# A change to a kernel

A Trainium2 kernel in Tile for eight cores. Each change is traced through the code before it is run; then its result is given, and at the end why.

## The inputs

From the reference program:

~~~python
kernel_name = 'mk_prb_d1_jaxref_r2_8f5741'
~~~

The reference program's inputs, by name, type and shape, before any split over the cores:

~~~text
L0_attn_x: bfloat16 [2, 4096, 512]
L0_attn_qkv_weight: bfloat16 [1536, 512]
L0_attn_proj_weight: bfloat16 [512, 512]
L0_attn_proj_bias: bfloat16 [512]
L0_ffn_enc_w: bfloat16 [512, 1024]
L0_ffn_enc_b: bfloat16 [1024]
L0_ffn_s2c_w: bfloat16 [1024, 64]
L0_ffn_s2c_b: bfloat16 [64]
L0_ffn_r_w1: bfloat16 [64, 64]
L0_ffn_r_b1: bfloat16 [64]
L0_ffn_r_w2: bfloat16 [64, 8]
L0_ffn_r_b2: bfloat16 [8]
L0_ffn_e_w1: bfloat16 [8, 64, 512]
L0_ffn_e_b1: bfloat16 [8, 512]
L0_ffn_e_w2: bfloat16 [8, 512, 64]
L0_ffn_e_b2: bfloat16 [8, 64]
L0_ffn_c2s_w: bfloat16 [64, 1024]
L0_ffn_c2s_b: bfloat16 [1024]
L0_ffn_dec_w: bfloat16 [1024, 512]
L0_ffn_dec_b: bfloat16 [512]
L0_ffn_ln_g: bfloat16 [512]
L0_ffn_ln_b: bfloat16 [512]
~~~

## The kernel

This version passes the check below.

~~~python
import concourse.bass as bass
from concourse import mybir
from concourse.replica_groups import get_cc_xor_peer_info
AF = mybir.ActivationFunctionType
ALU = mybir.AluOpType
AX = mybir.AxisListType
ET = mybir.EngineType
BF = mybir.dt.bfloat16
F32 = mybir.dt.float32
U32 = mybir.dt.uint32
P = 128
NT = 8
CH = 512
NCH = 2
TPC = CH // P
def input_shard_spec():
    return {"L0_attn_x": ("core_a", ("core_b", "hbm"), None)}
def kernel(tc, ins, outs):
    nc = tc.nc
    out = outs[0]
    x = ins["L0_attn_x"]
    groups = [list(range(8))]
    with tc.sbuf_pool(name="const", bufs=1) as cp, \
         tc.sbuf_pool(name="act", bufs=1) as ap, \
         tc.sbuf_pool(name="work", bufs=2) as wk, \
         tc.psum_pool(name="ps", bufs=1) as pp:
        NB = {"a": 5, "b": 3}
        def psum(tag, dtype=F32, n=512):
            return pp.tile([P, n], dtype, name="ps_" + tag, tag=tag, bufs=NB[tag])
        xt = x[:, :, :].rearrange("b (t p) c -> p (b t) c", p=P)
        x_sb = ap.tile([P, NT, 512], BF, name="x_sb")
        qkvw = ins["L0_attn_qkv_weight"][:, :].rearrange("(t p) c -> p t c", p=P)
        wn = wk.tile([P, 16, 512], BF, name="wn", tag="big", bufs=1)
        projw = ins["L0_attn_proj_weight"][:, :].rearrange("(t p) c -> p t c", p=P)
        enc_w = cp.tile([P, 4, 1024], BF, name="enc_w")
        dec_w = cp.tile([P, 8, 512], BF, name="dec_w")
        ew1 = cp.tile([P, 4, 512], BF, name="ew1")
        ew2 = cp.tile([P, 8, 4, 64], BF, name="ew2")
        s2cw = cp.tile([P, 8, 2, 64], BF, name="s2cw")
        c2sw = cp.tile([P, 1024], BF, name="c2sw")
        rw1 = cp.tile([P, P], BF, name="rw1")
        rw2 = cp.tile([P, 8], BF, name="rw2")
        brow = cp.tile([P, P], BF, name="brow")
        decb = cp.tile([P, 512], BF, name="decb")
        eb2 = cp.tile([P, 512], BF, name="eb2")
        g_bc = cp.tile([P, 512], BF, name="g_bc")
        pb_bc = cp.tile([P, 512], BF, name="pb_bc")
        lb_bc = cp.tile([P, 512], BF, name="lb_bc")
        nc.vector.memset(brow[:], 0.0)
        nc.vector.memset(rw1[:], 0.0)
        nc.vector.memset(rw2[:], 0.0)
        ident = cp.tile([P, P], BF, name="ident")
        nc.gpsimd.memset(ident[:], 1.0)
        nc.gpsimd.affine_select(out=ident[:], in_=ident[:], compare_op=ALU.is_equal, fill=0.0,
                                base=0, pattern=[[-1, P]], channel_multiplier=1)
        mhalf = cp.tile([P, 8], F32, name="mhalf")
        nc.gpsimd.memset(mhalf[:], -0.5)
        sy, sc, gp = nc.sync, nc.scalar, nc.gpsimd
        browe = cp.tile([P, P], BF, name="browe")
        encd = ins["L0_ffn_enc_w"][:, :].rearrange("(k p) h -> p k h", p=P)
        sy.dma_start(out=x_sb[:, 0:2, :], in_=xt[:, 0:2, :])
        sc.dma_start(out=x_sb[:, 2:4, :], in_=xt[:, 2:4, :])
        sy.dma_start(out=enc_w[:, :, 0:512], in_=encd[:, :, 0:512])
        sc.dma_start(out=enc_w[:, :, 512:1024], in_=encd[:, :, 512:1024])
        sy.dma_start(out=browe[0:8, :], in_=ins["L0_ffn_enc_b"][:].rearrange("(k p) -> k p", p=P))
        sy.dma_start(out=x_sb[:, 4:8, :], in_=xt[:, 4:8, :])
        sc.dma_start(out=wn[:, 4:8, :], in_=qkvw[:, 4:8, :])
        sc.dma_start(out=wn[:, 8:12, :], in_=qkvw[:, 8:12, :])
        warm = cp.tile([P, 1], F32, name="warm")
        nc.vector.memset(warm[:], 0.0)
        nc.scalar.activation(warm[:], warm[:], AF.Sigmoid)
        gp.dma_start(out=brow[0:32, :], in_=ins["L0_ffn_e_b1"][:, :].rearrange("e (k p) -> (e k) p", p=P))
        gp.dma_start(out=brow[40:48, :], in_=ins["L0_ffn_c2s_b"][:].rearrange("(k p) -> k p", p=P))
        s2cb = ins["L0_ffn_s2c_b"][:].unsqueeze(0)
        gp.dma_start(out=brow[48:49, 0:64], in_=s2cb)
        gp.dma_start(out=brow[48:49, 64:128], in_=s2cb)
        gp.dma_start(out=brow[49:50, 0:64], in_=ins["L0_ffn_r_b1"][:].unsqueeze(0))
        s2c_d = ins["L0_ffn_s2c_w"][:, :].rearrange("(k p) d -> p k d", p=P)
        sy.dma_start(out=s2cw[:, :, 0, :], in_=s2c_d)
        sy.dma_start(out=wn[:, 0:4, :], in_=qkvw[:, 0:4, :])
        sy.dma_start(out=wn[:, 12:16, :], in_=projw)
        sy.dma_start(out=rw1[0:64, 0:64], in_=ins["L0_ffn_r_w1"][:, :])
        sy.dma_start(out=rw2[0:64, :], in_=ins["L0_ffn_r_w2"][:, :])
        sy.dma_start(out=rw2[64:65, :], in_=ins["L0_ffn_r_b2"][:].unsqueeze(0))
        for a in range(2):
            sy.dma_start(out=ew1[a * 64:(a + 1) * 64, :, :],
                         in_=ins["L0_ffn_e_w1"][:, :, :].rearrange("(a b) d h -> b d a h", b=2)[a])
        sy.dma_start(out=ew2[:], in_=ins["L0_ffn_e_w2"][:, :, :].rearrange("e (k p) d -> p e k d", p=P))
        sy.dma_start(out=eb2[:], in_=ins["L0_ffn_e_b2"][:, :].flatten().partition_broadcast(P))
        sy.dma_start(out=c2sw[0:64, :], in_=ins["L0_ffn_c2s_w"][:, :])
        sy.dma_start(out=c2sw[64:128, :], in_=ins["L0_ffn_c2s_w"][:, :])
        sy.dma_start(out=dec_w[:], in_=ins["L0_ffn_dec_w"][:, :].rearrange("(k p) c -> p k c", p=P))
        sy.dma_start(out=decb[:], in_=ins["L0_ffn_dec_b"][:].partition_broadcast(P))
        sy.dma_start(out=pb_bc[:], in_=ins["L0_attn_proj_bias"][:].partition_broadcast(P))
        sy.dma_start(out=lb_bc[:], in_=ins["L0_ffn_ln_b"][:].partition_broadcast(P))
        sy.dma_start(out=g_bc[:], in_=ins["L0_ffn_ln_g"][:].partition_broadcast(P))
        def rstd_of(dst, var, n):
            nc.vector.tensor_scalar(out=dst, in0=var, scalar1=1e-5, scalar2=None, op0=ALU.add)
            return nc.gpsimd.tensor_tensor(out=dst, in0=dst, in1=mhalf[:, 0:n], op=ALU.pow)
        wT = cp.tile([P, 4, 2048], BF, name="wT")
        def wtrans(j, eng):
            for kt2 in range(2):
                ps = psum("b", BF, 1024)
                for a in range(2):
                    for o in range(4):
                        nc.tensor.transpose(ps[:, (a * 4 + o) * P:(a * 4 + o + 1) * P],
                                            wn[:, j * 4 + o, (kt2 * 2 + a) * P:(kt2 * 2 + a + 1) * P], ident[:])
                dst = wT[:, kt2 * 2:kt2 * 2 + 2, j * 512:(j + 1) * 512]
                src = ps[:].rearrange("p (a o) -> p a o", a=2)
                if eng == "v":
                    nc.vector.tensor_copy(dst, src)
                else:
                    nc.scalar.copy(dst, src)
        xnT = ap.tile([P, 4, NT * P], BF, name="xnT")
        mv = ap.tile([P, NT, 2], F32, name="mv")
        rstd = ap.tile([P, NT], F32, name="rstd")
        def ln_stats(t0):
            for t in (t0, t0 + 1):
                st = wk.tile([P, 6], F32, name="st")
                nc.vector.bn_stats(st[:], x_sb[:, t, :])
                nc.vector.bn_aggr(mv[:, t, :], st[:])
            return rstd_of(rstd[:, t0:t0 + 2], mv[:, t0:t0 + 2, 1], 2)
        def ln_norm(t, tag):
            xn = wk.tile([P, 512], BF, name="xn", bufs=2)
            nc.vector.tensor_scalar(out=xn[:], in0=x_sb[:, t, :], scalar1=mv[:, t, 0:1],
                                    scalar2=rstd[:, t:t + 1], op0=ALU.subtract, op1=ALU.mult)
            ps = psum(tag, BF, 512)
            for k in range(4):
                nc.tensor.transpose(ps[:, k * P:(k + 1) * P], xn[:, k * P:(k + 1) * P], ident[:])
            return ps
        def ln_copy(t, ps, eng):
            cpy = nc.scalar.copy if eng == "s" else nc.vector.tensor_copy
            cpy(xnT[:, :, t * P:(t + 1) * P], ps[:].rearrange("p (k n) -> p k n", k=4))
        def warm_pe(n):
            ps = psum("b")
            for _ in range(n):
                nc.tensor.matmul(ps[:, 0:P], lhsT=ident[:], rhs=ident[:], start=True, stop=True)
        k_sb = wk.tile([P, NT, 512], BF, name="k_sb", tag="r8")
        v_sb = wk.tile([P, NT, 4, 129], BF, name="v_sb", tag="r8")
        def kv(t):
            for which in range(2):
                ps = psum("b")
                for k in range(4):
                    nc.tensor.matmul(ps[:], lhsT=xnT[:, k, t * P:(t + 1) * P],
                                     rhs=wT[:, k, 512 * (which + 1):512 * (which + 2)],
                                     start=(k == 0), stop=(k == 3))
                if which == 0:
                    nc.scalar.activation(k_sb[:, t, :], ps[:], AF.Relu)
                else:
                    nc.vector.tensor_scalar_max(v_sb[:, t, :, 0:128], ps[:].rearrange("p (g n) -> p g n", g=4), 0.0)
        avg = cp.tile([P, P], BF, name="avg")
        mask = cp.tile([P, 8], F32, name="mask")
        iota = cp.tile([P, 8], F32, name="iota")
        def consts():
            nc.gpsimd.memset(avg[:], 1.0 / 128.0)
            nc.gpsimd.memset(mask[:], 1.0)
            nc.gpsimd.affine_select(out=mask[:], in_=mask[:], compare_op=ALU.is_ge, fill=0.0,
                                    base=0, pattern=[[-16, 8]], channel_multiplier=1)
            nc.gpsimd.affine_select(out=mask[:], in_=mask[:], compare_op=ALU.is_ge, fill=0.0,
                                    base=15, pattern=[[16, 8]], channel_multiplier=-1)
            for e in range(8):
                nc.gpsimd.memset(iota[:, e:e + 1], float(e))
            nc.gpsimd.memset(v_sb[:, :, :, 128:129], 1.0)
        bias = cp.tile([P, 64], F32, name="bias")
        biase = cp.tile([P, 8], F32, name="biase")
        with tc.manual_schedule(engines={ET.DVE, ET.PE, ET.Activation}):
            ln_stats(0)
            ln_stats(2)
            warm_pe(34)
            pss = [ln_norm(t, "a") for t in (0, 1)]
            ln_copy(0, pss[0], "s")
            pss += [ln_norm(t, "a") for t in (2, 3)]
            ln_copy(1, pss[1], "s")
            psb = psum("b", BF, 128)
            nc.tensor.transpose(psb[:, 0:8], browe[0:8, :], ident[0:8, 0:8])
            ln_copy(2, pss[2], "v")
            nc.vector.tensor_copy(biase[:], psb[:, 0:8])
            ln_copy(3, pss[3], "s")
            sp0 = wk.tile([P, 8, CH], BF, name="spk", tag="r8")
            pse = [psum("a") for _ in range(4)]
            for hf in range(2):
                for m in range(4):
                    for k in range(4):
                        nc.tensor.matmul(pse[m][:, hf * 256:(hf + 1) * 256], lhsT=enc_w[:, k, m * P:(m + 1) * P],
                                         rhs=xnT[:, k, hf * 256:(hf + 1) * 256], start=(k == 0), stop=(k == 3))
            for m in range(4):
                nc.scalar.activation(sp0[:, m, :], pse[m][:], AF.Sigmoid, bias=biase[:, m:m + 1])
            ln_stats(4)
            last_pow = ln_stats(6)
            for t in range(4, NT):
                ln_copy(t, ln_norm(t, "b"), "v")
        def bias_rest():
            psb = psum("b", BF, 128)
            nc.tensor.transpose(psb[:], brow[:], ident[:])
            nc.vector.tensor_copy(bias[:], psb[:, 0:64])
            nc.vector.memset(bias[64:65, 49:50], 1.0)
            nc.gpsimd.tensor_copy(s2cw[:, :, 1, :], s2cw[:, :, 0, :])
        vk_my = ap.tile([P, 4, 17], F32, name="vk_my")
        vk_all = ap.tile([P, 8, 68], F32, name="vk_all")
        out_all = ap.tile([P, NT, 7, 512], BF, name="out_all")
        def vk_partial():
            for g2 in range(2):
                ps = psum("b")
                for gi in range(2):
                    g = g2 * 2 + gi
                    for t in range(NT):
                        nc.tensor.matmul(ps[:, gi * 129:(gi + 1) * 129], lhsT=k_sb[:, t, g * P:(g + 1) * P],
                                         rhs=v_sb[:, t, g, :], start=(t == 0), stop=(t == NT - 1))
                for gi in range(2):
                    g = g2 * 2 + gi
                    tmp = wk.tile([P, 8, 16], F32, name="vktmp", bufs=1)
                    nc.vector.tensor_tensor(out=tmp[:], in0=ps[:, gi * 129:gi * 129 + 128].rearrange("p (h e) -> p h e", h=8),
                                            in1=mask[:].unsqueeze(2).to_broadcast([P, 8, 16]), op=ALU.mult)
                    nc.vector.tensor_reduce(out=vk_my[:, g, 0:16], in_=tmp[:].rearrange("p h e -> p e h"), axis=AX.X, op=ALU.add)
                    nc.vector.tensor_copy(vk_my[:, g, 16:17], ps[:, gi * 129 + 128:gi * 129 + 129])
        VKB = ap.tile([P, 4, 8, 16], BF, name="VKB")
        KSB = ap.tile([P, 4, 8], BF, name="KSB")
        def vk_sum():
            base = (nc.vector.partition_id() // 4) * 4
            vks = ap.tile([P, 4, 17], F32, name="vks")
            nc.vector.tensor_reduce(out=vks[:].rearrange("p a b -> p (a b)"),
                                    in_=vk_all[:, bass.ds(base, 4), :].rearrange("p r f -> p f r"),
                                    axis=AX.X, op=ALU.add)
            for g in range(4):
                nc.vector.tensor_tensor(out=VKB[:, g, :, :], in0=vks[:, g, 0:16].unsqueeze(1).to_broadcast([P, 8, 16]),
                                        in1=mask[:].unsqueeze(2).to_broadcast([P, 8, 16]), op=ALU.mult)
                nc.vector.tensor_scalar_mul(KSB[:, g, :], mask[:], vks[:, g, 16:17])
        qTs = {}
        def q_proj(c):
            qTs[c] = qT = wk.tile([P, 4, CH], BF, name="qT")
            for m in range(4):
                ps = psum("b")
                for k in range(4):
                    nc.tensor.matmul(ps[:], lhsT=wT[:, k, m * P:(m + 1) * P], rhs=xnT[:, k, c * CH:(c + 1) * CH],
                                     start=(k == 0), stop=(k == 3))
                nc.scalar.activation(qT[:, m, :], ps[:], AF.Relu)
        def enc(c, sp, ms):
            for m in ms:
                ps = psum("a")
                for k in range(4):
                    nc.tensor.matmul(ps[:], lhsT=enc_w[:, k, m * P:(m + 1) * P], rhs=xnT[:, k, c * CH:(c + 1) * CH],
                                     start=(k == 0), stop=(k == 3))
                nc.scalar.activation(sp[:, m, :], ps[:], AF.Sigmoid, bias=biase[:, m:m + 1])
            return sp
        def s2c(c, sp):
            ps = psum("a")
            for k in range(8):
                nc.tensor.matmul(ps[:], lhsT=s2cw[:, k, :, :], rhs=sp[:, k, :], start=(k == 0), stop=(k == 7))
            cont = wk.tile([P, CH], BF, name="cont", bufs=1)
            nc.vector.tensor_scalar_add(cont[:], ps[:], bias[:, 48:49])
            return cont
        def router(c, cont):
            ps = psum("a")
            nc.tensor.matmul(ps[:], lhsT=rw1[:], rhs=cont[:], start=True, stop=True)
            rh = wk.tile([P, CH], BF, name="rh", bufs=1)
            nc.vector.tensor_scalar(out=rh[:], in0=ps[:], scalar1=bias[:, 49:50], scalar2=0.0, op0=ALU.add, op1=ALU.max)
            lg = psum("a")
            for t in range(TPC):
                nc.tensor.matmul(lg[:, t * 8:(t + 1) * 8], lhsT=rh[:, t * P:(t + 1) * P], rhs=rw2[:], start=True, stop=True)
            lgs = wk.tile([P, TPC, 8], F32, name="lgs")
            nc.vector.tensor_copy(lgs[:].rearrange("p t e -> p (t e)"), lg[:, 0:TPC * 8])
            mx = wk.tile([P, TPC, 8], F32, name="mx")
            ix = wk.tile([P, TPC, 8], U32, name="ix")
            for t in range(TPC):
                nc.vector.max(mx[:, t, :], lgs[:, t, :])
                nc.vector.max_index(ix[:, t, :], mx[:, t, :], lgs[:, t, :])
            ixf = wk.tile([P, TPC, 2], F32, name="ixf")
            nc.vector.tensor_copy(ixf[:], ix[:, :, 0:2])
            w = wk.tile([P, TPC, 2], F32, name="wts")
            nc.vector.tensor_tensor(out=w[:, :, 0], in0=mx[:, :, 0], in1=mx[:, :, 1], op=ALU.subtract)
            nc.vector.tensor_tensor(out=w[:, :, 1], in0=mx[:, :, 1], in1=mx[:, :, 0], op=ALU.subtract)
            nc.scalar.activation(w[:], w[:], AF.Sigmoid)
            comb = wk.tile([P, TPC, 8], F32, name="comb")
            c2 = wk.tile([P, TPC, 8], F32, name="c2")
            iob = iota[:].unsqueeze(1).to_broadcast([P, TPC, 8])
            for j, dst in ((0, comb), (1, c2)):
                nc.vector.tensor_tensor(out=dst[:], in0=iob, in1=ixf[:, :, j:j + 1].to_broadcast([P, TPC, 8]), op=ALU.is_equal)
                nc.vector.tensor_tensor(out=dst[:], in0=dst[:], in1=w[:, :, j:j + 1].to_broadcast([P, TPC, 8]), op=ALU.mult)
            nc.vector.tensor_tensor(out=comb[:], in0=comb[:], in1=c2[:], op=ALU.add)
            return comb
        flip = [0]
        def e1(c, cont):
            eh = wk.tile([P, 8, 4, CH], BF, name="eh", tag="big", bufs=1)
            for a in range(4):
                for h in range(4):
                    pss = [psum("a"), psum("a")]
                    for b in range(2):
                        nc.tensor.matmul(pss[b][:], lhsT=ew1[b * 64:(b + 1) * 64, a, h * P:(h + 1) * P],
                                         rhs=cont[b * 64:(b + 1) * 64, :], start=True, stop=True)
                    for b in range(2):
                        e = a * 2 + b
                        bcol = bias[:, e * 4 + h:e * 4 + h + 1]
                        flip[0] += 1
                        if flip[0] % 8 in (0, 2, 4, 5, 7):
                            nc.scalar.activation(eh[:, e, h, :], pss[b][:], AF.Relu, bias=bcol)
                        else:
                            nc.vector.tensor_scalar(out=eh[:, e, h, :], in0=pss[b][:], scalar1=bcol, scalar2=0.0,
                                                    op0=ALU.add, op1=ALU.max)
            return eh
        def e2(c, eh, comb):
            mps = psum("a")
            for t in range(TPC):
                ps = psum("a")
                nc.tensor.matmul(ps[:], lhsT=avg[:], rhs=eb2[:], start=True, stop=False)
                for e in range(8):
                    for h in range(4):
                        nc.tensor.matmul(ps[:, e * 64:(e + 1) * 64], lhsT=eh[:, e, h, t * P:(t + 1) * P],
                                         rhs=ew2[:, e, h, :], start=False, stop=(e == 7 and h == 3))
                prod = wk.tile([P, 8, 64], BF, name="prod")
                nc.vector.tensor_tensor(out=prod[:], in0=ps[:].rearrange("p (e d) -> p e d", e=8),
                                        in1=comb[:, t, :].unsqueeze(2).to_broadcast([P, 8, 64]), op=ALU.mult)
                for j in range(4):
                    nc.tensor.matmul(mps[:, t * P:(t + 1) * P], lhsT=prod[:, 2 * j:2 * j + 2, :], rhs=ident[:],
                                     start=(j == 0), stop=(j == 3))
            moe = wk.tile([P, CH], BF, name="moe", bufs=1)
            nc.vector.tensor_copy(moe[:], mps[:])
            return moe
        def c2s(c, moe):
            rt = wk.tile([P, 8, CH], BF, name="rates", tag="r8")
            for m in range(8):
                ps = psum("a")
                nc.tensor.matmul(ps[:], lhsT=c2sw[:, m * P:(m + 1) * P], rhs=moe[:], start=True, stop=True)
                nc.scalar.activation(rt[:, m, :], ps[:], AF.Sigmoid, bias=bias[:, 40 + m:41 + m])
            return rt
        def attn_den(c):
            den = psum("b")
            for tl in range(TPC):
                for g in range(4):
                    nc.tensor.matmul(den[:, tl * 32 + g * 8:tl * 32 + (g + 1) * 8], lhsT=qTs[c][:, g, tl * P:(tl + 1) * P],
                                     rhs=KSB[:, g, :], start=True, stop=True)
            rec = wk.tile([P, TPC, 32], F32, name="rec")
            rf = rec[:].rearrange("p t h -> p (t h)")
            nc.vector.tensor_scalar_add(rf, den[:, 0:TPC * 32], 1e-15)
            nc.vector.reciprocal(rf, rf)
            return rec
        def attn(t, rec):
            tl = t % TPC
            num = psum("b")
            for g in range(4):
                nc.tensor.matmul(num[:, g * P:(g + 1) * P], lhsT=qTs[t // TPC][:, g, tl * P:(tl + 1) * P],
                                 rhs=VKB[:, g, :, :], start=True, stop=True)
            pi = wk.tile([P, 32, 16], BF, name="pi")
            nc.vector.tensor_tensor(out=pi[:], in0=num[:].rearrange("p (h e) -> p h e", h=32),
                                    in1=rec[:, tl, :].unsqueeze(2).to_broadcast([P, 32, 16]), op=ALU.mult)
            ps = psum("b", BF, 512)
            pif = pi[:].rearrange("p h e -> p (h e)")
            for k in range(4):
                nc.tensor.transpose(ps[:, k * P:(k + 1) * P], pif[:, k * P:(k + 1) * P], ident[:])
            piT = wk.tile([P, 512], BF, name="piT", bufs=4)
            nc.scalar.copy(piT[:], ps[:])
            return piT
        def proj(t, piT):
            y = psum("b")
            for k in range(4):
                nc.tensor.matmul(y[:], lhsT=piT[:, k * P:(k + 1) * P], rhs=wT[:, k, 1536:2048], start=(k == 0), stop=(k == 3))
            nc.vector.tensor_tensor(out=x_sb[:, t, :], in0=y[:], in1=x_sb[:, t, :], op=ALU.add)
        def dec(t, rt):
            tl = t % TPC
            ps = psum("b" if t < TPC else "a")
            nc.tensor.matmul(ps[:], lhsT=avg[:], rhs=decb[:], start=True, stop=False)
            for k in range(8):
                nc.tensor.matmul(ps[:], lhsT=rt[:, k, tl * P:(tl + 1) * P], rhs=dec_w[:, k, :], start=False, stop=(k == 7))
            d = wk.tile([P, 512], BF, name="dec")
            nc.scalar.activation(d[:], ps[:], AF.Sigmoid)
            st = wk.tile([P, 6], F32, name="st2")
            mv2 = wk.tile([P, 2], F32, name="mv2")
            rs2 = wk.tile([P, 1], F32, name="rs2")
            nc.vector.bn_stats(st[:], d[:])
            nc.vector.bn_aggr(mv2[:], st[:])
            rstd_of(rs2[:], mv2[:, 1:2], 1)
            if t < NT - 2:
                nb = wk.tile([P, 1], F32, name="nb")
                nc.vector.scalar_tensor_tensor(out=nb[:], in0=mv2[:, 0:1], scalar=-1.0, in1=rs2[:], op0=ALU.mult, op1=ALU.mult)
                nc.scalar.activation(d[:], d[:], AF.Identity, bias=nb[:], scale=rs2[:])
                nc.vector.tensor_tensor(out=d[:], in0=d[:], in1=g_bc[:], op=ALU.mult)
                nc.gpsimd.tensor_tensor(out=x_sb[:, t, :], in0=x_sb[:, t, :], in1=d[:], op=ALU.add)
            else:
                nc.vector.scalar_tensor_tensor(out=d[:], in0=d[:], scalar=mv2[:, 0:1], in1=g_bc[:],
                                               op0=ALU.subtract, op1=ALU.mult)
                nc.vector.scalar_tensor_tensor(out=x_sb[:, t, :], in0=d[:], scalar=rs2[:], in1=x_sb[:, t, :],
                                               op0=ALU.mult, op1=ALU.add)
        with tc.collective(replica_groups=groups, shared_outs=[vk_all[:], out_all[:]], sems=9) as cc:
            def exchange():
                inc = cc.remote_dma_broadcast_einops(vk_all[:], vk_my[:].rearrange("p a b -> p (a b)"),
                                                     remote_sem=cc.sems[8], repeat="R p f -> S p R f")
                cc.wait_inc(cc.sems[8], inc, acquire=[vk_all[:]])
            flat = out[:, :, :].rearrange("b (r t p) c -> t p (b r) c", r=4, p=P)
            def send_to_0(t):
                for arm in tc.SwitchCoreId([mybir.EngineType.Pool, mybir.EngineType.SP], n=128):
                    r = arm.logical % 8
                    if r:
                        peer = get_cc_xor_peer_info(arm.logical, r)
                        cc.remote_dma(out_all[:, t, r - 1, :], x_sb[:, t, :], remote_sem=cc.sems[t], pid=peer.peer_pid,
                                      routing_id=peer.peer_routing_id, dma_engine_mask=peer.peer_dma_mask)
                    else:
                        total = sum(get_cc_xor_peer_info(arm.logical + q, q).peer_dma_mask.bit_count() for q in range(1, 8))
                        cc.wait_inc(cc.sems[t], total, acquire=[out_all[:, t, :, :]])
                        nc.sync.dma_start(out=flat[t][:, 0, :], in_=x_sb[:, t, :])
                        nc.sync.dma_start(out=flat[t][:, 1:8, :], in_=out_all[:, t, :, :])
            with tc.issue_after(last_pow.ins):
                consts()
            enc(0, sp0, range(4, 8))
            bias_rest()
            wtrans(1, "s")
            wtrans(2, "v")
            wtrans(0, "s")
            wtrans(3, "v")
            cont = s2c(0, sp0)
            comb = router(0, cont)
            eh = e1(0, cont)
            for t in range(NT):
                kv(t)
            vk_partial()
            exchange()
            with tc.issue_after(cc.last_trigger.ins):
                nc.gpsimd.tensor_tensor(out=pb_bc[:], in0=pb_bc[:], in1=lb_bc[:], op=ALU.add)
                for t in range(NT):
                    nc.gpsimd.tensor_tensor(out=x_sb[:, t, :], in0=x_sb[:, t, :], in1=pb_bc[:], op=ALU.add)
            moe = e2(0, eh, comb)
            rt = c2s(0, moe)
            q_proj(0)
            vk_sum()
            sp1 = wk.tile([P, 8, CH], BF, name="spk", tag="r8")
            enc(1, sp1, range(8))
            cont = s2c(1, sp1)
            comb = router(1, cont)
            eh = e1(1, cont)
            rec = attn_den(0)
            for t in range(4):
                piT = attn(t, rec)
                dec(t, rt)
                proj(t, piT)
                send_to_0(t)
            q_proj(1)
            rec = attn_den(1)
            moe = e2(1, eh, comb)
            rt = c2s(1, moe)
            piT = [attn(t, rec) for t in range(4, NT)]
            dec(4, rt)
            proj(4, piT[0])
            send_to_0(4)
            dec(5, rt)
            proj(5, piT[1])
            send_to_0(5)
            dec(6, rt)
            dec(7, rt)
            proj(6, piT[2])
            send_to_0(6)
            proj(7, piT[3])
            send_to_0(7)
~~~

## The check

Each version is built for the chip and then run in the instruction-level simulator with its race detector on. The run must end, and the outputs must be finite and agree with the reference within bounds. A version can fail by a data race, a semaphore race, a deadlock, NaN or inf, wrong values, a read of memory that it has not written, or a refusal by the build. The simulator fills memory that was never written with NaN and refuses most reads of bytes that still belong to an earlier tile. Tile gives a tile its slot at its first write; tiles of one tag take their slots in the order in which the code first writes them, while other ready work may be reordered; a deadlock over slots is found when the kernel is built.

## Change 1, to the kernel above

~~~diff
--- before.py
+++ after.py
@@ -226,14 +226,15 @@
                                         in1=mask[:].unsqueeze(2).to_broadcast([P, 8, 16]), op=ALU.mult)
                 nc.vector.tensor_scalar_mul(KSB[:, g, :], mask[:], vks[:, g, 16:17])
         qTs = {}
-        def q_proj(c):
-            qTs[c] = qT = wk.tile([P, 4, CH], BF, name="qT")
-            for m in range(4):
+        def q_proj(c, ms=range(4)):
+            if c not in qTs:
+                qTs[c] = wk.tile([P, 4, CH], BF, name="qT")
+            for m in ms:
                 ps = psum("b")
                 for k in range(4):
                     nc.tensor.matmul(ps[:], lhsT=wT[:, k, m * P:(m + 1) * P], rhs=xnT[:, k, c * CH:(c + 1) * CH],
                                      start=(k == 0), stop=(k == 3))
-                nc.scalar.activation(qT[:, m, :], ps[:], AF.Relu)
+                nc.scalar.activation(qTs[c][:, m, :], ps[:], AF.Relu)
         def enc(c, sp, ms):
             for m in ms:
                 ps = psum("a")
@@ -254,6 +255,8 @@
             nc.tensor.matmul(ps[:], lhsT=rw1[:], rhs=cont[:], start=True, stop=True)
             rh = wk.tile([P, CH], BF, name="rh", bufs=1)
             nc.vector.tensor_scalar(out=rh[:], in0=ps[:], scalar1=bias[:, 49:50], scalar2=0.0, op0=ALU.add, op1=ALU.max)
+            return rh
+        def router2(c, rh):
             lg = psum("a")
             for t in range(TPC):
                 nc.tensor.matmul(lg[:, t * 8:(t + 1) * 8], lhsT=rh[:, t * P:(t + 1) * P], rhs=rw2[:], start=True, stop=True)
@@ -281,47 +284,54 @@
         flip = [0]
         def e1(c, cont):
             eh = wk.tile([P, 8, 4, CH], BF, name="eh", tag="big", bufs=1)
-            for a in range(4):
-                for h in range(4):
-                    pss = [psum("a"), psum("a")]
+            def burst(i):
+                a, hp = i // 2, i % 2
+                pss = [[psum("a"), psum("a")] for _ in range(2)]
+                for j in range(2):
+                    h = hp * 2 + j
                     for b in range(2):
-                        nc.tensor.matmul(pss[b][:], lhsT=ew1[b * 64:(b + 1) * 64, a, h * P:(h + 1) * P],
+                        nc.tensor.matmul(pss[j][b][:], lhsT=ew1[b * 64:(b + 1) * 64, a, h * P:(h + 1) * P],
                                          rhs=cont[b * 64:(b + 1) * 64, :], start=True, stop=True)
+                for j in range(2):
+                    h = hp * 2 + j
                     for b in range(2):
                         e = a * 2 + b
                         bcol = bias[:, e * 4 + h:e * 4 + h + 1]
                         flip[0] += 1
                         if flip[0] % 8 in (0, 2, 4, 5, 7):
-                            nc.scalar.activation(eh[:, e, h, :], pss[b][:], AF.Relu, bias=bcol)
+                            nc.scalar.activation(eh[:, e, h, :], pss[j][b][:], AF.Relu, bias=bcol)
                         else:
-                            nc.vector.tensor_scalar(out=eh[:, e, h, :], in0=pss[b][:], scalar1=bcol, scalar2=0.0,
+                            nc.vector.tensor_scalar(out=eh[:, e, h, :], in0=pss[j][b][:], scalar1=bcol, scalar2=0.0,
                                                     op0=ALU.add, op1=ALU.max)
-            return eh
+            return eh, [lambda i=i: burst(i) for i in range(8)]
         def e2(c, eh, comb):
             mps = psum("a")
-            for t in range(TPC):
+            moe = wk.tile([P, CH], BF, name="moe", bufs=1)
+            prods = {}
+            def main(t):
                 ps = psum("a")
                 nc.tensor.matmul(ps[:], lhsT=avg[:], rhs=eb2[:], start=True, stop=False)
                 for e in range(8):
                     for h in range(4):
                         nc.tensor.matmul(ps[:, e * 64:(e + 1) * 64], lhsT=eh[:, e, h, t * P:(t + 1) * P],
                                          rhs=ew2[:, e, h, :], start=False, stop=(e == 7 and h == 3))
-                prod = wk.tile([P, 8, 64], BF, name="prod")
+                prods[t] = prod = wk.tile([P, 8, 64], BF, name="prod")
                 nc.vector.tensor_tensor(out=prod[:], in0=ps[:].rearrange("p (e d) -> p e d", e=8),
                                         in1=comb[:, t, :].unsqueeze(2).to_broadcast([P, 8, 64]), op=ALU.mult)
+            def fold(t):
                 for j in range(4):
-                    nc.tensor.matmul(mps[:, t * P:(t + 1) * P], lhsT=prod[:, 2 * j:2 * j + 2, :], rhs=ident[:],
+                    nc.tensor.matmul(mps[:, t * P:(t + 1) * P], lhsT=prods[t][:, 2 * j:2 * j + 2, :], rhs=ident[:],
                                      start=(j == 0), stop=(j == 3))
-            moe = wk.tile([P, CH], BF, name="moe", bufs=1)
-            nc.vector.tensor_copy(moe[:], mps[:])
-            return moe
+                if t == TPC - 1:
+                    nc.vector.tensor_copy(moe[:], mps[:])
+            return moe, main, fold
         def c2s(c, moe):
             rt = wk.tile([P, 8, CH], BF, name="rates", tag="r8")
-            for m in range(8):
+            def part(m):
                 ps = psum("a")
                 nc.tensor.matmul(ps[:], lhsT=c2sw[:, m * P:(m + 1) * P], rhs=moe[:], start=True, stop=True)
                 nc.scalar.activation(rt[:, m, :], ps[:], AF.Sigmoid, bias=bias[:, 40 + m:41 + m])
-            return rt
+            return rt, part
         def attn_den(c):
             den = psum("b")
             for tl in range(TPC):
@@ -333,7 +343,7 @@
             nc.vector.tensor_scalar_add(rf, den[:, 0:TPC * 32], 1e-15)
             nc.vector.reciprocal(rf, rf)
             return rec
-        def attn(t, rec):
+        def attn1(t, rec):
             tl = t % TPC
             num = psum("b")
             for g in range(4):
@@ -342,6 +352,8 @@
             pi = wk.tile([P, 32, 16], BF, name="pi")
             nc.vector.tensor_tensor(out=pi[:], in0=num[:].rearrange("p (h e) -> p h e", h=32),
                                     in1=rec[:, tl, :].unsqueeze(2).to_broadcast([P, 32, 16]), op=ALU.mult)
+            return pi
+        def attn2(pi):
             ps = psum("b", BF, 512)
             pif = pi[:].rearrange("p h e -> p (h e)")
             for k in range(4):
@@ -373,13 +385,19 @@
                 nc.vector.scalar_tensor_tensor(out=nb[:], in0=mv2[:, 0:1], scalar=-1.0, in1=rs2[:], op0=ALU.mult, op1=ALU.mult)
                 nc.scalar.activation(d[:], d[:], AF.Identity, bias=nb[:], scale=rs2[:])
                 nc.vector.tensor_tensor(out=d[:], in0=d[:], in1=g_bc[:], op=ALU.mult)
-                nc.gpsimd.tensor_tensor(out=x_sb[:, t, :], in0=x_sb[:, t, :], in1=d[:], op=ALU.add)
+                eng = nc.gpsimd if t < TPC else nc.vector
+                eng.tensor_tensor(out=x_sb[:, t, :], in0=x_sb[:, t, :], in1=d[:], op=ALU.add)
             else:
                 nc.vector.scalar_tensor_tensor(out=d[:], in0=d[:], scalar=mv2[:, 0:1], in1=g_bc[:],
                                                op0=ALU.subtract, op1=ALU.mult)
                 nc.vector.scalar_tensor_tensor(out=x_sb[:, t, :], in0=d[:], scalar=rs2[:], in1=x_sb[:, t, :],
                                                op0=ALU.mult, op1=ALU.add)
         with tc.collective(replica_groups=groups, shared_outs=[vk_all[:], out_all[:]], sems=9) as cc:
+            def pool_bias():
+                with tc.issue_after(cc.last_trigger.ins):
+                    nc.gpsimd.tensor_tensor(out=pb_bc[:], in0=pb_bc[:], in1=lb_bc[:], op=ALU.add)
+                    for t in range(NT):
+                        nc.gpsimd.tensor_tensor(out=x_sb[:, t, :], in0=x_sb[:, t, :], in1=pb_bc[:], op=ALU.add)
             def exchange():
                 inc = cc.remote_dma_broadcast_einops(vk_all[:], vk_my[:].rearrange("p a b -> p (a b)"),
                                                      remote_sem=cc.sems[8], repeat="R p f -> S p R f")
@@ -399,52 +417,87 @@
                         nc.sync.dma_start(out=flat[t][:, 1:8, :], in_=out_all[:, t, :, :])
             with tc.issue_after(last_pow.ins):
                 consts()
-            enc(0, sp0, range(4, 8))
-            bias_rest()
-            wtrans(1, "s")
-            wtrans(2, "v")
-            wtrans(0, "s")
-            wtrans(3, "v")
-            cont = s2c(0, sp0)
-            comb = router(0, cont)
-            eh = e1(0, cont)
-            for t in range(NT):
-                kv(t)
-            vk_partial()
-            exchange()
-            with tc.issue_after(cc.last_trigger.ins):
-                nc.gpsimd.tensor_tensor(out=pb_bc[:], in0=pb_bc[:], in1=lb_bc[:], op=ALU.add)
-                for t in range(NT):
-                    nc.gpsimd.tensor_tensor(out=x_sb[:, t, :], in0=x_sb[:, t, :], in1=pb_bc[:], op=ALU.add)
-            moe = e2(0, eh, comb)
-            rt = c2s(0, moe)
-            q_proj(0)
-            vk_sum()
-            sp1 = wk.tile([P, 8, CH], BF, name="spk", tag="r8")
-            enc(1, sp1, range(8))
-            cont = s2c(1, sp1)
-            comb = router(1, cont)
-            eh = e1(1, cont)
-            rec = attn_den(0)
-            for t in range(4):
-                piT = attn(t, rec)
-                dec(t, rt)
-                proj(t, piT)
-                send_to_0(t)
-            q_proj(1)
-            rec = attn_den(1)
-            moe = e2(1, eh, comb)
-            rt = c2s(1, moe)
-            piT = [attn(t, rec) for t in range(4, NT)]
-            dec(4, rt)
-            proj(4, piT[0])
-            send_to_0(4)
-            dec(5, rt)
-            proj(5, piT[1])
-            send_to_0(5)
-            dec(6, rt)
-            dec(7, rt)
-            proj(6, piT[2])
-            send_to_0(6)
-            proj(7, piT[3])
-            send_to_0(7)
+            with tc.manual_schedule(engines={ET.PE}):
+                enc(0, sp0, range(4, 8))
+                wtrans(1, "s")
+                wtrans(2, "v")
+                bias_rest()
+                cont = s2c(0, sp0)
+                wtrans(0, "s")
+                wtrans(3, "v")
+                kv(0)
+                rh = router(0, cont)
+                kv(1)
+                comb = router2(0, rh)
+                eh, bursts = e1(0, cont)
+                for i in range(8):
+                    bursts[i]()
+                    if i + 2 < NT:
+                        kv(i + 2)
+                    if i == 6:
+                        vk_partial()
+                exchange()
+                pool_bias()
+                moe, main, fold = e2(0, eh, comb)
+                for t in range(TPC):
+                    main(t)
+                    if t:
+                        fold(t - 1)
+                q_proj(0, (0,))
+                fold(3)
+                q_proj(0, (1,))
+                rt, part = c2s(0, moe)
+                for m in range(8):
+                    part(m)
+                    if m % 4 == 3:
+                        q_proj(0, (2 + m // 4,))
+                sp1 = wk.tile([P, 8, CH], BF, name="spk", tag="r8")
+                vk_sum()
+                enc(1, sp1, range(8))
+                rec = attn_den(0)
+                cont = s2c(1, sp1)
+                pi = [attn1(0, rec)]
+                dec(0, rt)
+                rh = router(1, cont)
+                piT = [attn2(pi[0])]
+                pi.append(attn1(1, rec))
+                dec(1, rt)
+                comb = router2(1, rh)
+                piT.append(attn2(pi[1]))
+                eh, bursts = e1(1, cont)
+                for i in range(8):
+                    bursts[i]()
+                    if i < 2:
+                        proj(i, piT[i])
+                        send_to_0(i)
+                        pi.append(attn1(i + 2, rec))
+                        q_proj(1, (i,))
+                    elif i < 4:
+                        piT.append(attn2(pi[i]))
+                        dec(i, rt)
+                    elif i < 6:
+                        proj(i - 2, piT[i - 2])
+                        send_to_0(i - 2)
+                        q_proj(1, (i - 2,))
+                rec = attn_den(1)
+                moe, main, fold = e2(1, eh, comb)
+                pi, piT = {}, {}
+                for t in range(TPC):
+                    pi[t] = attn1(4 + t, rec)
+                    main(t)
+                    if t:
+                        fold(t - 1)
+                    piT[t] = attn2(pi[t])
+                proj(4, piT[0])
+                fold(3)
+                proj(5, piT[1])
+                rt, part = c2s(1, moe)
+                for m in range(8):
+                    part(m)
+                    if m == 3:
+                        proj(6, piT[2])
+                for t in range(4):
+                    dec(4 + t, rt)
+                    if t == 0:
+                        proj(7, piT[3])
+                    send_to_0(4 + t)
~~~

### Trace

1. Hunks in order.
   - `q_proj(c, ms)`: creates `qTs[c]` once and fills chosen m. Tag qT, PSUM "b".
   - `router` splits into `router` (rh) and `router2` (lg, max, comb). Tag "a".
   - `e1` becomes eight bursts of four "a" tiles.
   - `e2` becomes `main(t)`/`fold(t)`; mps is first written in fold(0).
   - `c2s` becomes `part(m)`; `attn` becomes `attn1`/`attn2`.
   - `dec`: for t = 4, 5 the final x_sb add moves from Pool to DVE.
   - `pool_bias` wraps the old Pool adds.
   - The main sequence is reordered inside `manual_schedule(engines={ET.PE})`, with vk_partial, vk_sum, bias_rest, wtrans, proj and sends all moved.

2. q_proj coverage. Chunk 0: (0,), (1,), then m=3 gives 2+0=2 and m=7 gives 3. Chunk 1: i=0, 1 give 0, 1, and i=4, 5 give i-2 = 2, 3. All four columns of each qT are written. attn_den(0) comes after the c2s(0) loop; attn_den(1) comes after burst 7. qT has bufs=2 and two tiles, so writing qTs[1] at i=0 leaves qTs[0] alone, which attn1(3) still reads at i=1.

3. Bursts. a = i//2 runs 0..3 and hp = i%2, so h = hp*2+j covers 0..3; e = a*2+b covers 0..7. i=0 writes e 0,1 with h 0,1; i=3 writes e 2,3 with h 2,3; i=7 writes e 6,7 with h 2,3. `lambda i=i` binds i early. Are four open "a" tiles too many? Bufs is 5. Besides eh's slot of tag "big" (step 7), the evacuations need only `bias` and the burst's own matmuls, so they free banks without later PE work. Within a burst each matmul has its own bank, so its two row groups do not share one there.

4. kv and vk_partial. kv(0), kv(1) precede the bursts; i=0..5 issue kv(2)..kv(7). vk_partial comes at i=6, after kv(7). kv reads wT columns 512..1535, written by wtrans(1) and wtrans(2) before kv(0). Column 128 of v_sb is written by `nc.gpsimd.memset(v_sb[:, :, :, 128:129], 1.0)` in consts, ahead in code. Each operand has its writer.

5. bias_rest moved behind wtrans(2) but stays before s2c(0), which needs `s2cw[:, :, 1, :]` and bias column 48. The router needs bias[64:65, 49:50], also set there. enc(0) uses biase, written in the first manual block. No read goes ahead of its writer.

6. Tag r8, two slots. First writes in code: sp0, v_sb (memset), k_sb (kv(0)), rates0 (part(0)), sp1 (enc(1)), rates1. Could k_sb wait for something PE issues later? It needs sp0's slot; sp0's last reader is s2c(0), and `cont = s2c(0, sp0)` stands before `kv(0)`. rates0 and sp1 need k_sb and v_sb, last read in vk_partial, earlier in PE order. rates1 needs sp1 (read by s2c(1)) or rates0 (dec(0..3), the last at i=3); both precede part(0) of chunk 1. No cycle arises.

7. Tag "big", one slot: wn, eh0, eh1. wn's last readers, wtrans(0) and wtrans(3), precede burst 0. eh0 is read by main(0..3) of chunk 0, all ahead of e1(1)'s bursts. The fixed PE order agrees with the slot order.

8. e2 pipeline. Order: main0, main1, fold0, main2, fold1, main3, fold2, fold3. prod has 2 slots: prod2 needs fold0 finished, and fold0 precedes main2; prod3 needs fold1, ahead of main3. If main2's evacuation waits for prod0, PE has already passed fold0. In "a", main0, main1 and mps occupy 3 of 5. mps stays open through fold3; main tiles rotate in the other four. In chunk 1 attn1/attn2 use only "b".

9. Accumulation bits. A start clears a whole 2 KiB bank's bits on the written quadrants, per the Trainium skill's PSUM page. Do the interleaved groups damage each other? main(t) accumulates 33 matmuls in its own bank, uninterrupted within that bank. Each fold finishes its j=0..3 group before the next fold starts in mps; the later start clears bits, not the finished data. That closes it.

10. moe has bufs=1 and is written when fold(3) runs; `part(m)` follows fold(3) in both chunks. moe1 waits on c2s(0)'s reads, long earlier on PE. cont1 waits on chunk 0's bursts and rh1 on router2(0), also earlier.

11. Attention lists. pi[0], pi[1] exist before e1(1); i=0, 1 append pi[2], pi[3]; i=2, 3 append piT[2], piT[3]; i=4, 5 use piT[2], piT[3]. pi has 2 slots: pi[2] needs attn2(pi[0]), issued; pi[3] needs attn2(pi[1]), issued. piT has 4 slots; the fifth comes after proj(0..3). Second half: pi[t] is consumed in the same trip, so the new dicts are right. "b" tiles (den, num, transpose, y, dec for t<4) are evacuated by DVE/ACT work depending only on earlier PE work; attn1(4) needs rec1 from attn_den(1), before it.

12. Completeness at each send. t=0: dec(0), proj(0), send. t=1 the same. t=2: dec at i=2, proj at i=4, send at i=4. t=3: i=3, i=5. t=4: proj(4), dec(4), send. t=5 likewise. t=6: proj at m=3, dec(6), send. t=7: proj(7) is issued at t==0 of the last loop, dec(7), send. Tiles 0..7 are each sent once, on sems[0..7] with unchanged totals.

13. Exchange and bias. vk_sum reads vk_all after `cc.wait_inc(cc.sems[8], inc, acquire=[vk_all[:]])`; attn_den(0) follows vk_sum. pool_bias still directly follows exchange, so `cc.last_trigger` names the same trigger. Might core 0 block its peers? Its per-tile wait needs peers' sends; of core 0's data the peers need only its exchange, which precedes every send through VKB/KSB and proj. No circle of cores.

14. Moved DVE add: x_sb and d are both bf16 SBUF tiles starting at partition 0, legal on DVE. Its order against proj's DVE add on the same tile comes from tracked accesses. For t = 4, 5 the sum is the same terms, in another rounding order at most.

15. Space: no tile grew; PSUM stays 5+3 = 8 banks. SwitchCoreId and the collective calls now sit inside a manual block naming only PE, while the switch names Pool and SP. The lines of manual_schedule are not printed, so nothing further is claimed.

16. Weighing: no fault was found. The riskiest new access is k_sb's first write under fixed PE order; `cont = s2c(0, sp0)` ahead of `kv(0)` closes it. Next is prod's rotation, closed by fold(t - 1) ahead of main(t + 1). The remaining doubt is the switch inside the manual block. The forecast is a pass.

Verdict before the run: it passes the check (chance of passing: 82 in 100).

### Result

The version passed the check.

## Why change 1 passed

A near version read memory that it had not written, or went out of bounds:

~~~text
concourse.bass_interp.WorkerFailure: Worker process crashed during simulation: 1 (exit code 1), 2 (exit code 1), 3 (exit code 1), 4 (exit code 1), 5 (exit code 1), 6 (exit code 1), 7 (exit code 1), 8 (exit code 1)
Worker 1 raised RuntimeError: Attempt to read data for sbuf tensor s2cw_112 (id: 12) accessed memory that's partially uninitialized
(The other workers' errors are in this exception's `raised`, and on stderr.)
~~~

From that version to this one:

~~~diff
--- before.py
+++ after.py
@@ -422,6 +422,6 @@
                 wtrans(1, "s")
                 wtrans(2, "v")
+                bias_rest()
                 cont = s2c(0, sp0)
-                bias_rest()
                 wtrans(0, "s")
                 wtrans(3, "v")
~~~

`s2c` multiplies with `lhsT=s2cw[:, k, :, :]`, both 64-column halves. The DMA fills only `s2cw[:, :, 0, :]`. The other half is written by one line, `nc.gpsimd.tensor_copy(s2cw[:, :, 1, :], s2cw[:, :, 0, :])`, inside `bias_rest()`. Tile orders a read after the writes that the code has already made, so the call must be traced before the first `s2c`. That rule rests on the language and the code.

Change 1 moves `bias_rest()` behind `wtrans(1, "s")` and `wtrans(2, "v")`, but keeps it ahead of `cont = s2c(0, sp0)`. The matmuls therefore wait for the Pool copy. The same call writes `bias`, whose column 48 `s2c` adds and whose column 49 `router` adds.

The near version differs only in that order: `cont = s2c(0, sp0)` came first and `bias_rest()` second. Its message, "sbuf tensor s2cw_112 ... partially uninitialized", fits exactly one half written. The reading matmul is likely the first of `s2c`; the message does not name the instruction. The `bias` read in the same `s2c` was also ahead of its writer there, but the message does not report it.

On a chip. No chip run of this version is shown, and a pass in the simulator leaves that open.

The trace in hindsight. Step 5 decided it: it sets `bias_rest` before `s2c(0)` and names both things needed from it, `s2cw[:, :, 1, :]` and bias column 48. Step 16 ranks the first write of `k_sb` as riskiest; the near version broke at the access closed in step 5 instead. The result settles the doubt of step 15, which rested on the unprinted `manual_schedule`: the switch and the collective calls inside a block naming only PE are accepted by the build. The slot orders of steps 6, 7 and 11 also found no deadlock.

To carry over. When a setup helper is moved within a reordered sequence, list every buffer it writes, including the second half of a tile whose first half comes by DMA. Check that each is written in code order before the first read.
